# A change to a kernel

A Trainium2 kernel in Tile for eight cores. Each change is traced through the code before it is run; then its result is given, and at the end why.

## The inputs

From the reference program:

~~~python
kernel_name = 'mk_vit_tower_cls_d1_tok_img256_r4_d1f86f'
~~~

The reference program's inputs, by name, type and shape, before any split over the cores:

~~~text
x: bfloat16 [64, 64, 64, 1]
cls_tok: bfloat16 [1, 1, 64]
L0_tok_p_w: bfloat16 [3, 32]
L0_tok_p_b: bfloat16 [32]
L0_tok_fw1: bfloat16 [4, 32, 32, 12, 12, 2]
L0_tok_fw2: bfloat16 [4, 32, 32, 12, 12, 2]
L0_tok_w_w: bfloat16 [4, 32, 32]
L0_tok_w_b: bfloat16 [4, 32]
L0_tok_bn_g: bfloat16 [4, 32]
L0_tok_bn_b: bfloat16 [4, 32]
L0_tok_q_w: bfloat16 [32, 1]
L0_tok_q_b: bfloat16 [1]
L0_attn_kln_weight: bfloat16 [8, 1, 8]
L0_attn_kln_bias: bfloat16 [8, 1, 8]
L0_attn_vln_weight: bfloat16 [8, 1, 8]
L0_attn_vln_bias: bfloat16 [8, 1, 8]
L0_ffn_router_w: bfloat16 [8, 64]
L0_ffn_w1: bfloat16 [8, 64, 64]
L0_ffn_b1: bfloat16 [8, 64]
L0_ffn_w2: bfloat16 [8, 64, 64]
L0_ffn_b2: bfloat16 [8, 64]
~~~

## The kernel

This version passes the check below. Parts that the changes do not touch are left out, as marked.

~~~python
import numpy as np
import concourse.bass as bass
import concourse.tile as tile
from concourse import mybir
F16 = mybir.dt.float16
F32 = mybir.dt.float32
BF = mybir.dt.bfloat16
I32 = mybir.dt.int32
ALU = mybir.AluOpType
AF = mybir.ActivationFunctionType
AX = mybir.AxisListType
NTOT = 64.0 * 4096.0
KORD = [0, 3, 6, 9, 12, 1, 4, 7, 10, 2, 5, 8, 11]
def input_shard_spec():
    return {"x": (("core_a", "core_b", "hbm"), None, None, None)}
class _Pack:
    def __init__(self, dt):
        self.cols, self.at, self.n, self.dt = [], {}, 0, dt
    def add(self, name, a):
        a = np.asarray(a, np.float64)
        full = np.zeros((128, a.shape[1]))
        full[: a.shape[0]] = a
        self.at[name] = (self.n, a.shape[1], a.shape[0])
        self.n += a.shape[1]
        self.cols.append(full)
    def data(self):
        return np.ascontiguousarray(np.concatenate(self.cols, 1).astype(self.dt))
def _tables():
# ... lines 29 to 49 left out
    thy = 2 * np.pi * np.outer(ky, n) / 64
    zr = np.stack([np.cos(thy), -np.sin(thy)], 1) * 2 / 8
    zi = np.stack([np.sin(thy), np.cos(thy)], 1) * 2 / 8
    E2[0, :, :, 1], E2[0, :, :, 0] = zr, zi
    E2[1, :, :, 2], E2[1, :, :, 3] = zr, zi
    for r in (4, 6):
        E2[0, :, :, r], E2[1, :, :, r] = zr, zr
        E2[0, :, :, r + 1], E2[1, :, :, r + 1] = -zi, zi
    E2 = E2.reshape(48, 512)
    for t in range(2):
        E2d = np.zeros((128, 512))
        E2d[t * 64 : t * 64 + 48] = E2
        h.add(f"E2{t}", E2d)
    def basis(q, r):
        if r < 4:
            if r < 2:
                a = 2 * np.pi * 3 * q * n / 64
                return (np.cos(a) if r == 1 else -np.sin(a)) / 8
            k = 3 * (q + 1)
        else:
            k = 3 * q + (1 if r < 6 else 2)
        a = 2 * np.pi * k * n / 64
        return (np.cos(a) if r % 2 == 0 else np.sin(a)) / 8
    E1 = np.zeros((4, 8, 4, 4, 64))
    for q in range(4):
        for r in range(8):
            for y in range(4):
                E1[q, r, y, y] = basis(q, r) if q or r else 1.0
    h.add("E1", E1.reshape(128, 256))
    B3 = np.zeros((4, 8, 4, 2, 8, 64))
    for rp in range(4):
        for q in range(4):
            for r2 in range(2):
                for b in range(8):
                    B3[rp, b, q, r2, b] = basis(q, rp * 2 + r2)
    s.add("B3", B3.reshape(128, 1024))
    I = np.eye(128)
    S = np.eye(128, k=32)
    D0 = np.zeros((128, 128))
    D0[:32, :32] = np.eye(32)
    er.add("I", I)
    for nm, a in (("I2", 2 * I), ("NI2", -2 * I), ("S2", 2 * S), ("NS2", -2 * S), ("D0", D0), ("ND0", -D0)):
        h.add(nm, a)
    h.add("m4", np.kron(np.eye(4), np.ones((32, 1))))
    er.add("rep", np.tile(np.eye(32), (1, 4)))
    er.add("m128", np.kron(np.eye(4), np.ones((32, 32))))
    er.add("mp", np.kron(np.eye(2), np.kron(np.ones((32, 1)), np.eye(2))))
    er.add("rep2", np.tile(np.repeat(np.eye(32), 2, 1), (1, 2)))
    f.add("d32", np.tile(np.eye(32), (4, 1)))
    er.add("ytab", n[None] * np.ones((64, 1)))
    sel = np.zeros((8, 4, 2, 64))
    for p in range(4):
        for e in range(2):
            sel[p * 2 + e, p, e] = 1
    s.add("sel", sel.reshape(8, 512))
    s.add("dl", np.tile(np.eye(8).reshape(1, 64), (64, 1)))
    f.add("one", np.ones((128, 1)))
    f.add("rnb", np.full((8, 128), 1.0 / NTOT))
    f.add("lm", np.tile(np.eye(4), (4, 1)))
    f.add("eps", np.full((128, 1), 1e-5))
    f.add("onerow", np.ones((1, 128)))
    f.add("Sel2", np.tile(2 * np.eye(32), (4, 1)))
    f.add("Sel0", 128 * np.eye(32))
    g = n / 63.0
    feats = [np.broadcast_to(g[:, None], (64, 64)), np.broadcast_to(g[None], (64, 64)), np.ones((64, 64))]
    Gc = np.zeros((4, 4))
    for i in range(3):
        for j in range(3):
            Gc[i + 1, j + 1] = 8 * (feats[i] * feats[j]).sum()
    f.add("Gc", Gc)
    s.add("i4", np.kron(np.eye(4), np.ones((1, 8))))
    f.add("xcol", (n / 63.0)[:, None])
    f.add("kvm", np.kron(np.eye(8), np.ones((8, 8))) / 65.0)
    m7 = np.zeros((7, 4))
    m7[:4] = np.eye(4)
    m7[4:6] = 1 / 63.0
    m7[6] = 1
    f.add("m7", m7)
    U = np.zeros((64, 4))
    U[:, 0] = 1
    f.add("U", U)
    Sc = np.zeros((3, 4, 2, 3, 36, 8))
    for fi, ft in enumerate(feats):
        C = np.stack([c1.T @ ft, s1.T @ ft], 1)
        for q in range(4):
            for sg in range(2):
                for jm in range(3):
                    k = 3 * q + (jm if sg == 0 else (3, 2, 1)[jm])
                    Sc[fi, q, sg, jm] = (C[k].reshape(128) @ F2[:, sg * 36 : sg * 36 + 36])[:, None]
    Scc = Sc.reshape(12, 1728).astype(np.float16)
    rows = np.stack([np.tile(n, 64), np.repeat(n, 64), np.ones(4096)])
    rows = np.stack([rows, rows], 1)
    return er, h, f, s, Scc, rows
def kernel(tc, ins, outs, dbg=None):
    from contextlib import ExitStack
    with ExitStack() as ctx:
        _body(ctx, tc, ins, outs, dbg)
def _body(ctx, tc, ins, outs, dbg):
    import ml_dtypes
    nc = tc.nc
    out = outs[0]
    er, h, f, s, Scc, rows = _tables()
    ed = nc.inline_tensor(er.data(), name="tab_e")
    hd = nc.inline_tensor(h.data(), name="tab_h")
    fd = nc.inline_tensor(f.data(), name="tab_f")
    sd = nc.inline_tensor(s.data(), name="tab_s")
    scd = nc.inline_tensor(Scc, name="tab_sc")
    rowd = nc.inline_tensor(np.ascontiguousarray(rows.astype(ml_dtypes.bfloat16)), name="tab_rows")
    cp = ctx.enter_context(tc.tile_pool(name="const", bufs=1))
    wp = ctx.enter_context(tc.tile_pool(name="wpool", bufs=1))
    vp = ctx.enter_context(tc.tile_pool(name="vpool", bufs=2))
    sp = ctx.enter_context(tc.tile_pool(name="work", bufs=1))
    sm = ctx.enter_context(tc.tile_pool(name="small", bufs=1))
    pt = ctx.enter_context(tc.tile_pool(name="pst", bufs=2, space=bass.MemoryType.PSUM))
    pA = ctx.enter_context(tc.tile_pool(name="psA", bufs=2, space=bass.MemoryType.PSUM))
    pg = ctx.enter_context(tc.tile_pool(name="psg", bufs=3, space=bass.MemoryType.PSUM))
    pG = ctx.enter_context(tc.tile_pool(name="psG", bufs=1, space=bass.MemoryType.PSUM))
    mm = nc.tensor.matmul
    x = ins["x"]
    xT = cp.tile([64, 8, 64], BF, name="xT")
    nc.sync.dma_start(out=xT[:], in_=x[:, :, :, 0].rearrange("b x y -> x b y"))
    et = cp.tile([128, er.n], F16, name="et")
    nc.scalar.dma_start(out=et[:], in_=ed[:, :])
    ht = cp.tile([128, h.n], F16, name="ht")
    def H(nm, rows=None, base=0):
        tb, pk = (et, er) if nm in er.at else (ht, h)
        o, w, r = pk.at[nm]
        return tb[base : base + (rows or r), o : o + w]
    fw = [ins["L0_tok_fw1"], ins["L0_tok_fw2"]]
    raws = []
    def load_raw(l):
        raw = wp.tile([128, 2, 32, 72], BF, name="raw", bufs=1)
        for sg in range(2):
            for q in range(4):
                k0 = 3 * q if sg == 0 else 9 - 3 * q
                src = fw[sg][l, :, :, k0 : k0 + 3, :, :].rearrange("i o k y r -> i o (k y r)")
                nc.sync.dma_start(out=raw[q * 32 : q * 32 + 32, sg], in_=src)
        raws.append(raw)
    load_raw(0)
    pw = ins["L0_tok_p_w"]
    pb = ins["L0_tok_p_b"][:]
    liftr = cp.tile([16, 32], BF, name="liftr")
    for fi in range(4):
        src = pw[fi : fi + 1, :] if fi < 3 else pb.rearrange("(o c) -> o c", o=1)
        nc.gpsimd.dma_start(out=liftr[fi * 4 : fi * 4 + 4], in_=src.broadcast_to([4, 32]))
    wst = cp.tile([32, 4, 32], BF, name="wst")
    nc.scalar.dma_start(out=wst[:], in_=ins["L0_tok_w_w"].rearrange("l c d -> c l d"))
    Ssb = sp.tile([16, 1728], F16, name="Ssb", tag="Yt")
    nc.scalar.dma_start(out=Ssb[4:16], in_=scd[:, :])
    ft = cp.tile([128, f.n], F32, name="ft")
    nc.scalar.dma_start(out=ft[:], in_=fd[:, :])
    def Fc(nm):
        o, w, r = f.at[nm]
        return ft[:r, o : o + w]
    wblk = [wp.tile([128, 72, 128, 2], BF, name=f"wblk{i}") for i in range(2)]
    z0 = wblk[0][:].rearrange("p m o r -> p (m o r)").bitcast(F32)
    nc.gpsimd.memset(z0[:, 4608:9216], 0.0)
    nc.vector.memset(z0[:, 0:2304], 0.0)
    def prep_unit(l, sg, q, eng):
        wf = wblk[l % 2][:].rearrange("p m o r -> p m (o r)")[:, :, q * 64 : q * 64 + 64]
        rf = raws[l][:].rearrange("p s o m -> p s (o m)")[:, sg]
        if eng == "a":
            nc.scalar.activation(
                wf[q * 32 : q * 32 + 32, sg * 36 : sg * 36 + 36].rearrange("p m (o r) -> p m o r", r=2),
                rf[q * 32 : q * 32 + 32].rearrange("p (o m r) -> p m o r", o=32, r=2),
                AF.Copy,
            )
            return
        o_ = wf.bitcast(I32)[q * 32 : q * 32 + 32, sg * 36 : sg * 36 + 36]
        i_ = rf.bitcast(I32)[q * 32 : q * 32 + 32].rearrange("p (o m) -> p m o", o=32)
        (nc.vector if eng == "v" else nc.gpsimd).tensor_copy(o_, i_)
    warm = cp.tile([128, 1], F32, name="warm")
    nc.scalar.activation(warm[:], Fc("eps"), AF.Sqrt)
    Xsb = sp.tile([128, 2, 3, 12, 3, 8], F16, name="Xsb")
    Xg = Xsb[:].rearrange("p s j k t b -> p (s j k t) b")
    a0 = pg.tile([128, 8, 13], F32, name="g")
# ... lines 226 to 229 left out
    A0T = sp.tile([128, 8, 13], F16, name="A0T")
    nc.vector.tensor_copy(A0T[:], a0[:])
    nc.vector.memset(z0[:, 2304:4608], 0.0)
    def xstage(ps, bi, lt):
        F2 = H("F2")
        g = ps[:, bi, :].rearrange("p (g c) -> p g c", g=6)
        mm(g[:, 0], lt(0), F2[:, 0:36], start=True, stop=True)
        mm(g[:, 3], lt(1), F2[:, 36:72], start=True, stop=True)
        mm(g[:, 1:6:4], lt(5), F2, start=True, stop=True)
        mm(g[:, 2:5:2], lt(9), F2, start=True, stop=True)
    lift = cp.tile([16, 4, 32], BF, name="lift")
    nc.vector.tensor_tensor(
        out=lift[:], in0=liftr[:].unsqueeze(1).broadcast_to([16, 4, 32]),
        in1=Fc("lm").unsqueeze(2).broadcast_to([16, 4, 32]), op=ALU.mult,
    )
    for bp in range(4):
        ps = pg.tile([4, 2, 216], F32, name="g")
# ... lines 247 to 255 left out
    for c in range(4):
        ps = pg.tile([128, 432], F32, name="g")
        mm(ps[:], lift[:].rearrange("p g c -> p (g c)"), Ssb[:, c * 432 : c * 432 + 432], start=True, stop=True)
        (nc.scalar.copy if c % 2 else nc.vector.tensor_copy)(Xf[:, c * 432 : c * 432 + 432], ps[:])
    def p4v(ap):
        return ap.rearrange("p (g d t) -> p g d t", g=2, t=2)
    def dvw(ap):
        return ap.unsqueeze(1).unsqueeze(3).broadcast_to([ap.shape[0], 2, 32, 2])
    def mvw(ap):
        return ap.rearrange("p (g t) -> p g t", t=2).unsqueeze(2).broadcast_to([ap.shape[0], 2, 32, 2])
    wstf = wst[:].rearrange("c l d -> c (l d)")
    wrp = pg.tile([128, 2, 128], F32, name="g")
    mm(wrp[:, 0], H("rep")[0:32], wstf, start=True, stop=True)
    mm(wrp[:, 1], H("rep2")[0:32], wstf, start=True, stop=True)
    wst_b = cp.tile([128, 4, 32], BF, name="wst_b")
    nc.vector.tensor_copy(wst_b[:].rearrange("p l d -> p (l d)"), wrp[:, 0])
    wsf = cp.tile([128, 4, 32], F32, name="wsf")
    nc.vector.tensor_copy(wsf[:].rearrange("p l d -> p (l d)"), wrp[:, 1])
    wbs = cp.tile([128, 4, 128], BF, name="wbs")
    wb2 = cp.tile([128, 4, 4, 32], BF, name="wb2")
    wb4 = cp.tile([128, 4, 4, 32], BF, name="wb4")
    m128 = H("m128").rearrange("p (g d) -> p g d", g=4)
    for l in range(1):
        nc.vector.scalar_tensor_tensor(
            out=wb2[:, l], in0=wst_b[:, l].unsqueeze(1).broadcast_to([128, 4, 32]), scalar=2.0, in1=m128,
            op0=ALU.mult, op1=ALU.mult,
        )
        nc.vector.tensor_scalar(out=wb4[:, l], in0=wb2[:, l], scalar1=2.0, scalar2=None, op0=ALU.mult)
        nc.vector.tensor_tensor(out=p4v(wbs[:, l]), in0=dvw(wsf[:, l]), in1=mvw(H("mp")), op=ALU.mult)
    w0f = cp.tile([128, 4, 32], F32, name="w0f")
    nc.vector.memset(w0f[:], 0.0)
    nc.vector.tensor_scalar(out=w0f[0:32], in0=wst[:], scalar1=128.0, scalar2=None, op0=ALU.mult)
    for (sg, q), eng in zip([(0, 0), (0, 1), (0, 2), (0, 3), (1, 0), (1, 1), (1, 2), (1, 3)], "pvavvavv"):
        prep_unit(0, sg, q, eng)
    Ysb = sp.tile([128, 3, 8, 64], F16, name="Ysb")
    nc.gpsimd.memset(Ysb[:].rearrange("p j b m -> p (j b m)").bitcast(F32), 0.0)
    nc.sync.dma_start(out=ht[:], in_=hd[:, :])
    pwT = cp.tile([32, 4], BF, name="pwT")
    nc.sync.dma_start(out=pwT[:, 0:3], in_=pw.rearrange("f c -> c f"))
    nc.sync.dma_start(out=pwT[:, 3:4], in_=pb.rearrange("(c o) -> c o", o=1))
    gbrow = cp.tile([128, 2, 4, 32], BF, name="gbrow")
    for i, nm in enumerate(("g", "b")):
        nc.sync.dma_start(
            out=gbrow[:, i].rearrange("p l d -> p (l d)"),
            in_=ins["L0_tok_bn_" + nm].rearrange("(o l) d -> o (l d)", o=1).broadcast_to([128, 128]),
        )
    qrow = cp.tile([128, 32], BF, name="qrow")
    nc.sync.dma_start(out=qrow[:], in_=ins["L0_tok_q_w"].rearrange("d o -> o d").broadcast_to([128, 32]))
    qb = cp.tile([128, 1], BF, name="qb")
    nc.sync.dma_start(out=qb[:], in_=ins["L0_tok_q_b"][:].rearrange("(o d) -> o d", o=1).broadcast_to([128, 1]))
    raw_img = vp.tile([4, 2, 4096], BF, name="vs", bufs=1)
    for bg in range(2):
        nc.sync.dma_start(out=raw_img[:, bg], in_=x[bg * 4 : bg * 4 + 4].rearrange("b x y o -> b (x y o)"))
    img = vp.tile([128, 2, 4096], BF, name="v", bufs=1)
    nc.gpsimd.memset(img[:].rearrange("p g f -> p (g f)").bitcast(F32), 0.0)
    for bg in range(2):
        nc.vector.tensor_copy(
            img[0:4, bg].rearrange("p (y x) -> p y x", y=64), raw_img[:, bg].rearrange("p (x y) -> p y x", y=64)
        )
    nc.gpsimd.dma_start(out=img[4:7], in_=rowd[:, :, :])
    st = cp.tile([128, s.n], F16, name="st")
    def Sc_(nm):
        o, w, r = s.at[nm]
        return st[:r, o : o + w]
    hT = cp.tile([128, 5, 64], F32, name="hT")
    clsb = cp.tile([128, 64], BF, name="clsb")
    nc.sync.dma_start(out=clsb[:], in_=ins["cls_tok"].rearrange("a b c -> (a b) c").broadcast_to([128, 64]))
    lnp = cp.tile([128, 4, 64], BF, name="lnp")
    for i, nm in enumerate(("kln_weight", "kln_bias", "vln_weight", "vln_bias")):
        nc.sync.dma_start(
            out=lnp[:, i], in_=ins["L0_attn_" + nm].rearrange("h o d -> o (h d)").broadcast_to([128, 64])
        )
    rwT = cp.tile([64, 8], BF, name="rwT")
    nc.sync.dma_start(out=rwT[:], in_=ins["L0_ffn_router_w"].rearrange("e d -> d e"))
    w1 = cp.tile([64, 8, 64], BF, name="w1")
    nc.sync.dma_start(out=w1[:], in_=ins["L0_ffn_w1"].rearrange("e d f -> d e f"))
    w2 = cp.tile([128, 4, 64], BF, name="w2")
    nc.sync.dma_start(out=w2[:], in_=ins["L0_ffn_w2"].rearrange("(p e) f d -> (e f) p d", e=2))
    b1 = cp.tile([128, 4], BF, name="b1")
    nc.sync.dma_start(out=b1[:], in_=ins["L0_ffn_b1"].rearrange("(p e) f -> (e f) p", e=2))
    b1T = cp.tile([4, 128], BF, name="b1T")
    nc.sync.dma_start(out=b1T[:], in_=ins["L0_ffn_b1"].rearrange("(p e) f -> p (e f)", e=2))
    b2 = cp.tile([8, 64], BF, name="b2")
    nc.sync.dma_start(out=b2[:], in_=ins["L0_ffn_b2"][:, :])
    nc.sync.dma_start(out=st[:], in_=sd[:, :])
    load_raw(1)
    z1 = wblk[1][:].rearrange("p m o r -> p (m o r)").bitcast(F32)
    for i in range(4):
        nc.gpsimd.memset(z1[:, i * 2304 : i * 2304 + 2304], 0.0)
    pw7 = cp.tile([32, 7], BF, name="pw7")
    nc.vector.tensor_copy(pw7[:, 0:4], pwT[:, 0:1].broadcast_to([32, 4]))
    nc.vector.tensor_copy(pw7[:, 4:7], pwT[:, 1:4])
    p7 = pg.tile([7, 32], F32, name="g")
    mm(p7[:], pw7[:], wst_b[0:32, 0, :], start=True, stop=True)
    lsk = cp.tile([128, 128], F16, name="lsk")
    nc.vector.memset(lsk[:], 0.0)
    nc.vector.tensor_tensor(out=p4v(lsk[0:7]), in0=dvw(p7[:]), in1=mvw(Fc("m7")), op=ALU.mult)
    p4 = pg.tile([4, 32], F32, name="g")
    mm(p4[:], pwT[:], wst_b[0:32, 0, :], start=True, stop=True)
    Pf = cp.tile([4, 32], F32, name="Pf")
    nc.vector.tensor_copy(Pf[:], p4[:])
    T4 = cp.tile([64, 4], F32, name="T4")
    T4z = cp.tile([64, 4], F32, name="T4z")
    jk = sp.tile([64, 512], F32, name="jk", tag="ATsb")
# ... lines 360 to 364 left out
    nc.vector.scalar_tensor_tensor(
        out=jk[:].rearrange("p (b y) -> p b y", b=8), in0=xT[:], scalar=1.0 / 63, in1=H("ytab").unsqueeze(1).broadcast_to([64, 8, 64]), op0=ALU.mult, op1=ALU.mult, accum_out=T4[:, 2:3]
    )
    nc.vector.tensor_reduce(out=T4[:, 3:4], in_=xTf, axis=AX.X, op=ALU.add)
    nc.vector.tensor_tensor(out=T4[:, 1:2], in0=T4[:, 3:4], in1=Fc("xcol"), op=ALU.mult)
    nc.vector.tensor_copy(T4z[:, 1:4], T4[:, 1:4])
    g4 = pg.tile([4, 4], F32, name="g")
    mm(g4[:], Fc("U"), T4[:], start=True, stop=False)
    mm(g4[:], T4z[:], Fc("U"), start=False, stop=True)
    Gf = cp.tile([4, 4], F32, name="Gf")
    nc.vector.tensor_tensor(out=Gf[:], in0=g4[:], in1=Fc("Gc"), op=ALU.add)
    for l in range(1, 4):
        nc.vector.scalar_tensor_tensor(
            out=wb2[:, l], in0=wst_b[:, l].unsqueeze(1).broadcast_to([128, 4, 32]), scalar=2.0, in1=m128,
            op0=ALU.mult, op1=ALU.mult,
        )
        nc.vector.tensor_scalar(out=wb4[:, l], in0=wb2[:, l], scalar1=2.0, scalar2=None, op0=ALU.mult)
        nc.vector.tensor_tensor(out=p4v(wbs[:, l]), in0=dvw(wsf[:, l]), in1=mvw(H("mp")), op=ALU.mult)
    gq = cp.tile([128, 32], F32, name="gq")
    nc.vector.tensor_tensor(out=gq[:], in0=gbrow[:, 0, 3], in1=qrow[:], op=ALU.mult)
    gqd = cp.tile([128, 32], F32, name="gqd")
    nc.vector.tensor_tensor(out=gqd[:], in0=gq[:], in1=Fc("d32"), op=ALU.mult)
    wgq = cp.tile([128, 32], F32, name="wgq")
    nc.vector.tensor_tensor(out=wgq[:], in0=gq[:], in1=wsf[:, 3], op=ALU.mult)
    bq = cp.tile([128, 32], F32, name="bq")
    c0 = cp.tile([128, 1], F32, name="c0")
    nc.vector.scalar_tensor_tensor(
        out=bq[:], in0=gbrow[:, 1, 3], scalar=1.0, in1=qrow[:], op0=ALU.mult, op1=ALU.mult, accum_out=c0[:]
    )
    nc.vector.tensor_tensor(out=c0[:], in0=c0[:], in1=qb[:], op=ALU.add)
    gw = cp.tile([128, 4, 640], F16, name="gw")
    bT = cp.tile([64, 640], F16, name="bT")
    cT = cp.tile([8, 640], F16, name="cT")
    for t in (gw[:, :, 520:640], bT[:, 520:640], cT[:, 520:640]):
        nc.gpsimd.memset(t, 0.0)
    eng = {"n": 0}
    def evac(o_, i_, pat="va"):
        e = pat[eng["n"] % len(pat)]
        eng["n"] += 1
        if e == "v":
            nc.vector.tensor_copy(o_, i_)
        else:
            nc.scalar.activation(o_, i_, AF.Copy)
    def busy(n, after):
        with tc.issue_after(after):
            ps = pt.tile([128, 512], F32, name="t")
            for _ in range(n):
                mm(ps[:], H("I"), H("E20"), start=True, stop=True)
    def u_loop(l, v_cur, Zt, wsS, vs_old):
        vs = vs_old if vs_old is not None else vp.tile([128, 32, 256], F16, name="vs", bufs=1)
        ATsb = sp.tile([128, 2, 2, 13, 64], F16, name="ATsb", tag="ATsb")
        G = pG.tile([128, 128], F32, name="G")
        Asb = [vp.tile([128, 13, 2, 64], F16, name=f"Asb{bg}", bufs=1) for bg in range(2)]
        aps = {}
        def f1g(yg):
            c = yg // 4
            if yg % 4 == 0:
                for bg in range(2):
                    aps[bg] = pA.tile([128, 8, 52], F32, name="A")
            for bg in range(2):
                for h_ in range(2):
                    vb = vs[:, yg * 2 + h_, bg * 128 : bg * 128 + 128]
                    mm(aps[bg][:, (yg % 4) * 2 + h_, :], vb, F1, start=True, stop=True)
                    mm(
                        G[:], vb, vb, start=yg == 0 and bg == 0 and h_ == 0,
                        stop=yg == 15 and bg == 1 and h_ == 1,
                    )
                if yg % 4 == 3:
                    o_ = Asb[bg][:, :, :, c * 16 : c * 16 + 16].rearrange("p k s y -> p y s k")
                    i_ = aps[bg][:].rearrange("p i (y s k) -> p (i y) s k", y=2, s=2)
# ... lines 435 to 438 left out
        for yg in range(16):
            u = pg.tile([128, 2, 256], F32, name="g")
            for h_ in range(2):
                o = (yg * 2 + h_) * 128
                for bg in range(2):
                    mm(
                        u[:, h_, bg * 128 : bg * 128 + 128], v_cur[:, bg, o : o + 128], wsS[:],
                        start=h_ == 0 and bg == 0, stop=False,
                    )
            for h_ in range(2):
                mm(
                    u[:, h_], H("E1")[:, h_ * 128 : h_ * 128 + 128],
                    Zt[:, yg].rearrange("p g o t -> p (g o t)"), start=False, stop=h_ == 1,
                )
            o_, i_ = vs[:, yg * 2 : yg * 2 + 2], u[:]
            if yg % 2 == 0:
                nc.scalar.activation(o_, i_, AF.Relu)
            else:
                nc.vector.tensor_scalar(out=o_, in0=i_, scalar1=0.0, scalar2=None, op0=ALU.max)
            if vs_old is not None and yg in (0, 1, 4, 5):
                to_channels(vs_old, v_cur, [(2 + yg // 4, yg % 2)], "a" if yg % 2 else "v")
            if yg >= 2:
                f1g(yg - 2)
        f1g(14)
        f1g(15)
        for bg in range(2):
            for k0 in (0, 8):
                kn = min(8, 13 - k0)
                tp = pt.tile([128, 8, 128], F16, name="t")
# ... lines 468 to 475 left out
            for bp in range(2):
                ps = pg.tile([128, 2, 216], F32, name="g")
# ... lines 478 to 484 left out
        v_new = vp.tile([128, 2, 4096], F16, name="v", bufs=1)
        to_channels(vs, v_new, [(0, 0), (0, 1)], "va")
        return vs, G, v_new
    def to_channels(vs, v, parts, engs):
        for (c, bg), e in zip(parts, engs):
            tp = pt.tile([128, 8, 128], F16, name="t")
            for i in range(8):
                nc.tensor.transpose(tp[:, i, :], vs[:, c * 8 + i, bg * 128 : bg * 128 + 128], H("I"))
            o_, i_ = v[:, bg, c * 1024 : c * 1024 + 1024], tp[:].rearrange("p i f -> p (i f)")
            if e == "a":
                nc.scalar.activation(o_, i_, AF.Copy)
            else:
                nc.vector.tensor_copy(o_, i_)
    v_cur = img
    G = None
    for l in range(4):
        W = wblk[l % 2]
        Yt = sp.tile([128, 12, 128], F16, name="Yt", tag="Yt")
        hp = pg.tile([128, 32], F32, name="g")
        PP = sm.tile([128, 32], F32, name="PP")
# ... lines 505 to 508 left out
        else:
            Gm = sm.tile([128, 128], F32, name="Gm")
            nc.vector.tensor_tensor(out=p4v(Gm[:]), in0=p4v(G[:]), in1=mvw(H("mp")), op=ALU.mult)
            mm(hp[:], Gm[:], wsf[:, l], start=True, stop=True)
            nc.vector.tensor_tensor(out=PP[:], in0=hp[:], in1=wsf[:, l], op=ALU.mult)
            kk = 128
        rp = pG.tile([1, 64], F32, name="G", tag="G")
        if l == 3:
            to_channels(vs, v_new, [(c, bg) for c in range(1, 4) for bg in range(2)], "vavava")
        T3 = sm.tile([128, 3], F32, name="T3")
        def mix(j):
            yp = pg.tile([128, 2, 12, 16], F32, name="g")
            for sg in range(2):
                jm = j if sg == 0 else (0, 2, 1)[j]
                for ky in range(12):
                    m = sg * 36 + jm * 12 + ky
                    xx = Xsb[:, sg, jm, ky].rearrange("p t b -> p (t b)")
                    mm(yp[:, sg, ky, :], W[:, m, :, 0], xx[:, 8:24], start=True, stop=False)
                    mm(yp[:, sg, ky, :], W[:, m, :, 1], xx[:, 0:16], start=False, stop=True)
            evac(Ysb[:, j, :, 0:48], yp[:].rearrange("p s k (r b) -> p b (s k r)", b=8), "a")
        def tpose(j):
            tp = pt.tile([128, 8, 128], F16, name="t")
            for bp in range(4):
                nc.tensor.transpose(
                    tp[:, bp, :], Ysb[:, j, bp * 2 : bp * 2 + 2, :].rearrange("p b m -> p (b m)"), H("I")
                )
            nc.vector.tensor_copy(Yt[:, j * 4 : j * 4 + 4], tp[:, 0:4])
        def stat(j):
            V = pA.tile([128, 2, 12, 2, 8], F32, name="A")
            for sg in range(2):
                jm = j if sg == 0 else (0, 2, 1)[j]
                X1 = Xsb[:, sg, jm, :, 1:3, :]
                mm(V[:, sg, 1:12], wb2[:, l].rearrange("p g d -> p (g d)"), X1[:, 1:12], start=sg == 0, stop=False)
                mm(V[:, sg, 0], wb4[:, l].rearrange("p g d -> p (g d)"), X1[:, 0], start=False, stop=False)
            Yj = Ysb[:, j, :, 0:48].rearrange("p b m -> p m b")
            mm(V[:].rearrange("p s k r b -> p (s k r) b"), H("I"), Yj, start=False, stop=False)
            if j == 0:
                mm(V[:, 0, 0, 0, :], H("S2"), Ysb[:, 0, :, 24], start=False, stop=False)
                mm(V[:, 0, 0, 1, :], H("NS2"), Ysb[:, 0, :, 25], start=False, stop=False)
                mm(V[:, 0, 0, 0, :], H("D0"), Ysb[:, 0, :, 0], start=False, stop=False)
                mm(V[:, 0, 0, 1, :], H("ND0"), Ysb[:, 0, :, 1], start=False, stop=True)
            else:
                mm(V[:, 0, 0, 0, :], H("I2"), Ysb[:, j, :, 24], start=False, stop=False)
                mm(V[:, 0, 0, 1, :], H("NI2"), Ysb[:, j, :, 25], start=False, stop=True)
            jv = sm.tile([128, 48, 8], F16, name="jv")
            nc.vector.scalar_tensor_tensor(
                out=jv[:], in0=V[:].rearrange("p s k r b -> p (s k r) b"), scalar=1.0, in1=Yj,
                op0=ALU.mult, op1=ALU.mult, accum_out=T3[:, j : j + 1],
            )
        if l < 3:
            Zsb = sp.tile([128, 16, 4, 32, 2], F16, name="Zsb")
            Zt = sp.tile([128, 16, 4, 32, 2], F16, name="Zt")
            zf, ztf = (t[:].rearrange("p g b r t -> p g b (r t)").bitcast(F32) for t in (Zsb, Zt))
        def zstep(b):
            zp = pg.tile([128, 512], F32, name="g")
            for j in range(3):
                q0, qn = ((0, 256), (256, 128), (384, 128))[j]
                z_mm = mm(
                    zp[:, q0 : q0 + qn], Yt[:, j * 4 + b // 2, :], H(f"E2{b % 2}")[:, q0 : q0 + qn],
                    start=j == 0, stop=j == 2,
                )
            o_ = Zsb[:, :, b // 2, :, b % 2].rearrange("p g (r y) -> p r g y", r=8)
            i_ = zp[:].rearrange("p (r g y) -> p r g y", r=8, g=16)
            if b == 3:
                nc.vector.tensor_copy(o_, i_)
            else:
                nc.scalar.activation(o_, i_, AF.Copy)
            if b % 2:
                nc.vector.memset(Zsb[0:32, :, b // 2, 0:4, :], 1.0)
                nc.vector.transpose(ztf[:, :, b // 2, :], zf[:, :, b // 2, :])
            return z_mm.ins
        mix(0)
        mix(1)
# ... lines 582 to 595 left out
        yd = sm.tile([128, 2], F32, name="yd")
        nc.vector.tensor_reduce(out=yd[:, 0:1], in_=Ysb[:, 0, :, 0], axis=AX.X, op=ALU.add)
        nc.vector.tensor_reduce(out=yd[:, 1:2], in_=Xsb[:, 0, 0, 0, 1, :], axis=AX.X, op=ALU.add)
        with tc.high_priority(offset=400):
            mm(rp[:, 0:32], Fc("one")[0:kk], PP[0:kk], start=True, stop=False)
            mm(rp[:, 32:64], yd[0:32, 0:1], Fc("Sel0"), start=False, stop=False)
            mm(rp[:, 32:64], yd[:, 1:2], w0f[:, l], start=False, stop=False)
            for j in range(3):
                mm(rp[:, 0:32], T3[:, j : j + 1], Fc("Sel2"), start=False, stop=j == 2)
            mine = sm.tile([1, 64], F32, name="mine")
            nc.vector.tensor_copy(mine[:], rp[:])
        if l < 3:
            for b in range(2, 8):
                zi = zstep(b)
                busy(1 if b < 7 else 7, zi)
        every = sm.tile([8, 64], F32, name="every")
        with tc.collective(replica_groups=[list(range(8))], shared_outs=[every[:]], sems=1) as cc:
            (recv,) = cc.sems
            cc.remote_dma_broadcast_einops(every[:], mine[:], remote_sem=recv, repeat="R p f -> S (R p) f")
            cc.wait_inc(recv, 16, acquire=[every[:]])
        with tc.high_priority(offset=400):
            cb = pA.tile([128, 64], F32, name="A")
            cb_mm = mm(cb[:], Fc("rnb"), every[:], start=True, stop=True)
            mean = cb[:, 32:64]
            rs = sm.tile([128, 32], F32, name="rs")
            nc.scalar.activation(rs[:], mean, AF.Square)
            nc.vector.tensor_tensor(out=rs[:], in0=cb[:, 0:32], in1=rs[:], op=ALU.subtract)
            nc.scalar.activation(rs[:], rs[:], AF.Sqrt, bias=Fc("eps"))
            nc.vector.reciprocal(rs[:], rs[:])
        if l == 3:
            v_cur = v_new
            break
        busy(4, cb_mm.ins)
        with tc.high_priority(offset=400):
            sS = sm.tile([128, 32, 2], F16, name="sS")
            sX = sm.tile([128, 32, 2], F16, name="sX")
            def d2(ap):
                return ap.unsqueeze(2).broadcast_to([ap.shape[0], 32, 2])
            nc.vector.tensor_tensor(out=sS[:], in0=d2(rs[:]), in1=d2(gbrow[:, 0, l]), op=ALU.mult)
            nc.vector.tensor_tensor(out=sX[:], in0=d2(rs[:]), in1=d2(gbrow[:, 0, l]), op=ALU.mult)
            wsS = sm.tile([128, 128], F16, name="wsS")
            sSf = sS[:].rearrange("p d t -> p (d t)")
            nc.vector.tensor_tensor(
                out=wsS[:].rearrange("p (g m) -> p g m", g=2), in1=sSf.unsqueeze(1).broadcast_to([128, 2, 64]),
                in0=(lsk[:] if l == 0 else wbs[:, l]).rearrange("p (g m) -> p g m", g=2), op=ALU.mult,
            )
            mb = sm.tile([4, 32], F32, name="mb")
            nc.vector.tensor_tensor(out=mb[:], in0=mean[0:4], in1=sS[0:4, :, 0], op=ALU.mult)
            nc.vector.tensor_tensor(out=sX[0:4], in0=d2(gbrow[0:4, 1, l]), in1=d2(mb[:]), op=ALU.subtract)
        if True:
            for u, (sg, q) in enumerate([(a, b) for a in range(2) for b in range(4)]):
                prep_unit(l + 1, sg, q, "p")
        sXf = sX[:].rearrange("p d t -> p (d t)")
        for c in range(4):
            z_ = Zt[:, 4 * c : 4 * c + 4].rearrange("p g b o t -> p (g b) (o t)")
            nc.vector.tensor_tensor(out=z_, in0=z_, in1=sXf.unsqueeze(1).broadcast_to([128, 16, 64]), op=ALU.mult)
        if l + 2 < 4:
            load_raw(l + 2)
        if l > 0:
            v_cur = v_new
            with tc.issue_after(cb_mm.ins):
                to_channels(vs, v_cur, [(1, 0), (1, 1)], "aa")
        vs, G, v_new = u_loop(l, v_cur, Zt, wsS, vs if l > 0 else None)
        if dbg is not None:
            dbg(f"vs{l}", vs)
    jq = sm.tile([128, 32], F32, name="jq")
    acol = sm.tile([128, 3], F32, name="acol")
    nc.vector.scalar_tensor_tensor(
        out=jq[:], in0=rs[:], scalar=1.0, in1=gqd[:], op0=ALU.mult, op1=ALU.mult, accum_out=acol[:, 0:1]
    )
    Aq = sm.tile([128, 4], F16, name="Aq")
    nc.vector.tensor_scalar(out=Aq[:], in0=H("m4"), scalar1=acol[:, 0:1], scalar2=None, op0=ALU.mult)
    jw = sm.tile([128, 32], F32, name="jw")
    nc.vector.scalar_tensor_tensor(
        out=jw[:], in0=rs[:], scalar=1.0, in1=wgq[:], op0=ALU.mult, op1=ALU.mult, accum_out=acol[:, 1:2]
    )
    wa = sm.tile([128, 4], F16, name="wa")
    nc.vector.tensor_scalar(out=wa[:], in0=H("mp"), scalar1=acol[:, 1:2], scalar2=None, op0=ALU.mult)
    nc.vector.tensor_tensor(out=rs[:], in0=rs[:], in1=mean, op=ALU.mult)
    nc.vector.scalar_tensor_tensor(
        out=jq[:], in0=rs[:], scalar=1.0, in1=gq[:], op0=ALU.mult, op1=ALU.mult, accum_out=acol[:, 2:3]
    )
    ac = sm.tile([128, 1], F32, name="ac")
    nc.vector.tensor_tensor(out=ac[:], in0=c0[:], in1=acol[:, 2:3], op=ALU.subtract)
    yq = pg.tile([48, 3, 8, 4], F32, name="g")
# ... lines 681 to 683 left out
    Yp = sm.tile([48, 3, 32], F16, name="Yp")
    nc.vector.tensor_copy(Yp[:].rearrange("p j m -> p (j m)"), yq[:].rearrange("p j b q -> p (j b q)"))
    hps = [pA.tile([128, 4, 32], F32, name="A") for _ in range(2)]
    for bg in range(2):
        for yy in range(32):
            mm(hps[bg][:, :, yy], v_cur[:, bg, yy * 128 : yy * 128 + 128], wa[:], start=yy == 0, stop=False)
    zq = pg.tile([128, 128], F32, name="g")
    for rpi in range(4):
# ... lines 692 to 695 left out
    Zq = sm.tile([128, 2, 64], F16, name="Zq")
    nc.vector.tensor_copy(Zq[:].rearrange("p r y -> p (r y)"), zq[:])
    B3 = Sc_("B3").rearrange("p (r b x) -> p r b x", r=2, b=8)
    for b in range(8):
        for r2 in range(2):
            for y2 in range(2):
                mm(
                    hps[b // 4][y2 * 64 : y2 * 64 + 64, b % 4, :], B3[:, r2, b, :], Zq[:, r2, y2::2],
                    start=False, stop=b % 4 == 3 and r2 == 1,
                )
    nc.gpsimd.tensor_copy(hT[:, 4], clsb[:])
    for bg in range(2):
        hv = hps[bg][:].rearrange("p (g t) y -> p g t y", t=2)
        for y2 in range(2):
            for t in range(2):
# ... lines 711 to 715 left out
                else:
                    nc.vector.tensor_scalar(out=o_, in0=i_, scalar1=a_, scalar2=None, op0=ALU.add)
    if dbg is not None:
        dbg("hT", hT)
    def bc(ap, n):
        return ap.unsqueeze(2).broadcast_to([128, ap.shape[1], n])
    h40 = hT[:].rearrange("p k (h d) -> p (k h) d", d=8)
    mh = sm.tile([128, 40], F32, name="mh")
    nc.vector.tensor_reduce(out=mh[:], in_=h40, axis=AX.X, op=ALU.add)
    dd = sp.tile([128, 40, 8], F32, name="dd", tag="lnd")
# ... lines 726 to 728 left out
    d2 = sp.tile([128, 40, 8], F32, name="d2", tag="lnq")
    nc.scalar.activation(d2[:], dd[:], AF.Square)
    mh5 = mh[:].rearrange("p (k h) -> p k h", h=8)
    mu = sm.tile([128, 5], F32, name="mu")
    nc.vector.tensor_reduce(out=mu[:], in_=mh5, axis=AX.X, op=ALU.add)
    me = sm.tile([128, 5, 8], F32, name="me")
# ... lines 735 to 738 left out
    qv = sm.tile([128, 40], F32, name="qv")
    nc.vector.tensor_reduce(out=qv[:], in_=d2[:], axis=AX.X, op=ALU.add)
    sv = sm.tile([128, 40], F32, name="sv")
# ... lines 742 to 745 left out
    rt = sm.tile([128, 5], F32, name="rt")
    nc.vector.tensor_reduce(out=rt[:], in_=me[:], axis=AX.X, op=ALU.add)
    nc.scalar.activation(rt[:], rt[:], AF.Sqrt, scale=1.0 / 64, bias=Fc("eps"))
    fa = sm.tile([128, 5, 8], F32, name="fa")
# ... lines 750 to 753 left out
    nh = sp.tile([128, 5, 64], F16, name="nh")
# ... lines 755 to 758 left out
    r1 = sm.tile([128, 5], F32, name="r1")
    nc.vector.reciprocal(r1[:], rt[:])
    nmr = sm.tile([128, 5], F32, name="nmr")
    nc.vector.scalar_tensor_tensor(out=nmr[:], in0=mu[:], scalar=-1.0 / 64, in1=r1[:], op0=ALU.mult, op1=ALU.mult)
    kt = sp.tile([128, 5, 64], F16, name="kvh0")
    vt = sp.tile([128, 5, 64], F16, name="kvh1")
# ... lines 765 to 768 left out
    xah = sp.tile([128, 5, 64], F16, name="xah")
# ... lines 770 to 777 left out
    hx = sp.tile([128, 5, 64], F32, name="hx")
    nc.gpsimd.tensor_tensor(out=hx[:], in0=hT[:], in1=xah[:], op=ALU.add)
    KV = sp.tile([64, 8, 64], F16, name="KV")
    kvps = [pA.tile([64, 4, 64], F32, name="A") for _ in range(2)]
# ... lines 782 to 787 left out
    def transposeT(src, name):
        tp = pt.tile([64, 5, 128], F16, name="t")
        for i in range(5):
            nc.tensor.transpose(tp[:, i, :], src[:, i, :], H("I"))
        r = sp.tile([64, 5, 128], F16, name=name)
        nc.scalar.activation(r[:], tp[:], AF.Copy)
        return r
    xaT = transposeT(xah, "xaT")
    qm = sp.tile([64, 8, 8], F16, name="qm")
# ... lines 797 to 803 left out
    op_ = pg.tile([128, 5, 64], F32, name="g")
# ... lines 805 to 807 left out
    opc = pg.tile([8, 64], F32, name="g")
    for b in range(8):
        mm(opc[:], qm[:, b, :], KV[:, b, :], start=b == 0, stop=b == 7)
    h2 = sp.tile([128, 5, 64], F32, name="h2")
# ... lines 812 to 816 left out
    def p65(t):
        return t[:, 0:520].rearrange("p (b n) -> p b n", n=65)
    bs = sm.tile([128, 5, 6], F32, name="bs")
    bm = sm.tile([128, 5, 2], F32, name="bm")
# ... lines 821 to 824 left out
    r2_ = sm.tile([128, 5], F32, name="r2_")
    nc.scalar.activation(r2_[:], bm[:, :, 1], AF.Sqrt, bias=Fc("eps"))
    dummy = sm.tile([128, 1], F32, name="dummy")
    nc.scalar.activation(dummy[:], r2_[:, 0:1], AF.Exp)
    r3 = sm.tile([128, 5], F32, name="r3")
    nc.vector.reciprocal(r3[:], r2_[:])
    tnh = sp.tile([128, 5, 64], F16, name="tnh")
# ... lines 832 to 836 left out
    base = sp.tile([128, 5, 64], F16, name="base")
    nc.vector.tensor_tensor(out=base[:], in0=h2[:], in1=tnh[:], op=ALU.add)
    tp = pt.tile([64, 5, 128], F16, name="t")
    for i in range(5):
        nc.tensor.transpose(tp[:, i, :], tnh[:, i, :], H("I"))
    btp = pt.tile([64, 5, 128], F16, name="t")
# ... lines 843 to 846 left out
    tT = sp.tile([64, 5, 128], F16, name="tT")
    nc.vector.tensor_copy(tT[:], tp[:])
    lg = pg.tile([128, 5, 8], F32, name="g")
    for i in range(5):
        lg_ = mm(lg[:, i, :], tT[:, i, :], rwT[:], start=True, stop=True)
    mx = sm.tile([128, 5, 8], F32, name="mx")
    for i in range(5):
        nc.vector.max(out=mx[:, i, :], in_=lg[:, i, :])
    ee = sm.tile([128, 5, 8], F32, name="ee")
    nc.vector.tensor_tensor(out=ee[:], in0=lg[:], in1=mx[:, :, 0:1].broadcast_to([128, 5, 8]), op=ALU.subtract)
    ee_ = nc.scalar.activation(ee[:], ee[:], AF.Exp)
    mk = sm.tile([128, 5, 8], F32, name="mk")
    nc.vector.tensor_tensor(out=mk[:], in0=lg[:], in1=mx[:, :, 1:2].broadcast_to([128, 5, 8]), op=ALU.is_ge)
    b1f = sm.tile([128, 4], F32, name="b1f")
# ... lines 861 to 864 left out
    ss = sm.tile([128, 5], F32, name="ss")
    nc.vector.tensor_reduce(out=ss[:], in_=ee[:], axis=AX.X, op=ALU.add)
    s2_ = sm.tile([128, 5], F32, name="s2_")
# ... lines 868 to 870 left out
    cmb = sm.tile([128, 5, 8], F16, name="cmb")
# ... lines 872 to 874 left out
    gcl = pA.tile([128, 4, 8], F32, name="A")
    for p in range(4):
        w1p = w1[:, 2 * p : 2 * p + 2, :].rearrange("d e f -> d (e f)")
        hh = pg.tile([128, 512], F32, name="g") if p < 3 else pA.tile([128, 512], F32, name="A")
# ... lines 879 to 885 left out
    for p in range(4):
        gl = sp.tile([128, 512], F16, name=f"gl{p}", tag=f"gl{p}")
        nc.scalar.activation(gl[:], hhs[p][:], AF.Gelu, bias=b1f[:, p : p + 1])
        gls.append(gl)
    glc = sp.tile([128, 4, 8], F16, name="glc")
    with tc.issue_after(ee_.ins):
        nc.scalar.activation(glc[:], gcl[:], AF.Gelu)
    ctp = pt.tile([8, 5, 128], F16, name="t")
# ... lines 894 to 899 left out
    for p in range(4):
        if p in (0, 2):
            cbp = pt.tile([128, 8, 64], F32, name="t")
        elif p == 1:
            cbp = pG.tile([128, 8, 64], F32, name="G")
        else:
            cbp = pg.tile([128, 8, 64], F32, name="g")
        mm(cbp[:], sel[:, p * 128 : p * 128 + 128], p65(cT)[:, :, 1:65], start=True, stop=True)
        cbs.append(cbp)
    gcc = pg.tile([128, 4, 8], F32, name="g")
    for p in range(4):
        mm(gcc[:, p, :], sel[:, p * 128 : p * 128 + 128], p65(cT)[:, :, 0], start=p == 0, stop=p == 3)
    for p in range(4):
        o_, g_ = p65(gw[:, p])[:, :, 1:65], gls[p][:].rearrange("p (b x) -> p b x", b=8)
# ... lines 914 to 917 left out
        else:
            cs = sp.tile([128, 8, 64], F16, name=f"cs{p}")
            nc.scalar.activation(cs[:], cbs[p][:], AF.Copy)
            nc.vector.tensor_tensor(out=o_, in0=g_, in1=cs[:], op=ALU.mult)
    fo = pg.tile([128, 5, 64], F32, name="g")
    def tok(ap, i):
        return ap[:, i:640:5]
# ... lines 925 to 932 left out
    res = sp.tile([104, 320], BF, name="res")
    nc.vector.tensor_copy(res[:], fo[0:104].rearrange("p i d -> p (i d)"))
    ev = sp.tile([104, 8, 320], BF, name="ev", tag="Zt")
# ... lines 936 to 943 left out
~~~

## The check

Each version is built for the chip and then run in the instruction-level simulator with its race detector on. The run must end, and the outputs must be finite and agree with the reference within bounds. A version can fail by a data race, a semaphore race, a deadlock, NaN or inf, wrong values, a read of memory that it has not written, or a refusal by the build. The simulator fills memory that was never written with NaN and refuses most reads of bytes that still belong to an earlier tile. Tile gives a tile its slot at its first write; tiles of one tag take their slots in the order in which the code first writes them, while other ready work may be reordered; a deadlock over slots is found when the kernel is built.

## Change 1, to the kernel above

~~~diff
--- before.py
+++ after.py
@@ -137,7 +137,7 @@
                     k = 3 * q + (jm if sg == 0 else (3, 2, 1)[jm])
                     Sc[fi, q, sg, jm] = (C[k].reshape(128) @ F2[:, sg * 36 : sg * 36 + 36])[:, None]
     Scc = Sc.reshape(12, 1728).astype(np.float16)
-    rows = np.stack([np.tile(n, 64), np.repeat(n, 64), np.ones(4096)])
+    rows = np.stack([np.repeat(n, 64), np.tile(n, 64), np.ones(4096)])
     rows = np.stack([rows, rows], 1)
     return er, h, f, s, Scc, rows
 def kernel(tc, ins, outs, dbg=None):
@@ -303,15 +303,10 @@
     nc.sync.dma_start(out=qrow[:], in_=ins["L0_tok_q_w"].rearrange("d o -> o d").broadcast_to([128, 32]))
     qb = cp.tile([128, 1], BF, name="qb")
     nc.sync.dma_start(out=qb[:], in_=ins["L0_tok_q_b"][:].rearrange("(o d) -> o d", o=1).broadcast_to([128, 1]))
-    raw_img = vp.tile([4, 2, 4096], BF, name="vs", bufs=1)
-    for bg in range(2):
-        nc.sync.dma_start(out=raw_img[:, bg], in_=x[bg * 4 : bg * 4 + 4].rearrange("b x y o -> b (x y o)"))
     img = vp.tile([128, 2, 4096], BF, name="v", bufs=1)
     nc.gpsimd.memset(img[:].rearrange("p g f -> p (g f)").bitcast(F32), 0.0)
     for bg in range(2):
-        nc.vector.tensor_copy(
-            img[0:4, bg].rearrange("p (y x) -> p y x", y=64), raw_img[:, bg].rearrange("p (x y) -> p y x", y=64)
-        )
+        nc.sync.dma_start(out=img[0:4, bg], in_=x[bg * 4 : bg * 4 + 4].rearrange("b x y o -> b (x y o)"))
     nc.gpsimd.dma_start(out=img[4:7], in_=rowd[:, :, :])
     st = cp.tile([128, s.n], F16, name="st")
     def Sc_(nm):
@@ -410,7 +405,8 @@
             ps = pt.tile([128, 512], F32, name="t")
             for _ in range(n):
                 mm(ps[:], H("I"), H("E20"), start=True, stop=True)
-    def u_loop(l, v_cur, Zt, wsS, vs_old):
+    imv = img[:].rearrange("p g (x y) -> p g y x", y=64)
+    def u_loop(l, v_cur, Zt, wsS, vs_old, zscale):
         vs = vs_old if vs_old is not None else vp.tile([128, 32, 256], F16, name="vs", bufs=1)
         ATsb = sp.tile([128, 2, 2, 13, 64], F16, name="ATsb", tag="ATsb")
         G = pG.tile([128, 128], F32, name="G")
@@ -442,7 +438,8 @@
                 o = (yg * 2 + h_) * 128
                 for bg in range(2):
                     mm(
-                        u[:, h_, bg * 128 : bg * 128 + 128], v_cur[:, bg, o : o + 128], wsS[:],
+                        u[:, h_, bg * 128 : bg * 128 + 128],
+                        v_cur[:, bg, o : o + 128] if l else imv[:, bg, yg * 4 + h_ * 2 : yg * 4 + h_ * 2 + 2], wsS[:],
                         start=h_ == 0 and bg == 0, stop=False,
                     )
             for h_ in range(2):
@@ -455,6 +452,8 @@
                 nc.scalar.activation(o_, i_, AF.Relu)
             else:
                 nc.vector.tensor_scalar(out=o_, in0=i_, scalar1=0.0, scalar2=None, op0=ALU.max)
+            if yg in (1, 3, 5):
+                zscale(yg * 2 + 2, 4)
             if vs_old is not None and yg in (0, 1, 4, 5):
                 to_channels(vs_old, v_cur, [(2 + yg // 4, yg % 2)], "a" if yg % 2 else "v")
             if yg >= 2:
@@ -601,13 +600,14 @@
             mm(rp[:, 32:64], yd[0:32, 0:1], Fc("Sel0"), start=False, stop=False)
             mm(rp[:, 32:64], yd[:, 1:2], w0f[:, l], start=False, stop=False)
             for j in range(3):
-                mm(rp[:, 0:32], T3[:, j : j + 1], Fc("Sel2"), start=False, stop=j == 2)
+                rp_mm = mm(rp[:, 0:32], T3[:, j : j + 1], Fc("Sel2"), start=False, stop=j == 2)
             mine = sm.tile([1, 64], F32, name="mine")
             nc.vector.tensor_copy(mine[:], rp[:])
         if l < 3:
             for b in range(2, 8):
                 zi = zstep(b)
-                busy(1 if b < 7 else 7, zi)
+                if b in (3, 5, 7):
+                    busy(1 if b < 7 else 7, zi if b < 7 else rp_mm.ins)
         every = sm.tile([8, 64], F32, name="every")
         with tc.collective(replica_groups=[list(range(8))], shared_outs=[every[:]], sems=1) as cc:
             (recv,) = cc.sems
@@ -621,7 +621,8 @@
             nc.scalar.activation(rs[:], mean, AF.Square)
             nc.vector.tensor_tensor(out=rs[:], in0=cb[:, 0:32], in1=rs[:], op=ALU.subtract)
             nc.scalar.activation(rs[:], rs[:], AF.Sqrt, bias=Fc("eps"))
-            nc.vector.reciprocal(rs[:], rs[:])
+            if l == 3:
+                nc.vector.reciprocal(rs[:], rs[:])
         if l == 3:
             v_cur = v_new
             break
@@ -631,8 +632,8 @@
             sX = sm.tile([128, 32, 2], F16, name="sX")
             def d2(ap):
                 return ap.unsqueeze(2).broadcast_to([ap.shape[0], 32, 2])
-            nc.vector.tensor_tensor(out=sS[:], in0=d2(rs[:]), in1=d2(gbrow[:, 0, l]), op=ALU.mult)
-            nc.vector.tensor_tensor(out=sX[:], in0=d2(rs[:]), in1=d2(gbrow[:, 0, l]), op=ALU.mult)
+            nc.vector.tensor_tensor(out=sS[:], in0=d2(gbrow[:, 0, l]), in1=d2(rs[:]), op=ALU.divide)
+            nc.vector.tensor_tensor(out=sX[:], in0=d2(gbrow[:, 0, l]), in1=d2(rs[:]), op=ALU.divide)
             wsS = sm.tile([128, 128], F16, name="wsS")
             sSf = sS[:].rearrange("p d t -> p (d t)")
             nc.vector.tensor_tensor(
@@ -646,16 +647,18 @@
             for u, (sg, q) in enumerate([(a, b) for a in range(2) for b in range(4)]):
                 prep_unit(l + 1, sg, q, "p")
         sXf = sX[:].rearrange("p d t -> p (d t)")
-        for c in range(4):
-            z_ = Zt[:, 4 * c : 4 * c + 4].rearrange("p g b o t -> p (g b) (o t)")
-            nc.vector.tensor_tensor(out=z_, in0=z_, in1=sXf.unsqueeze(1).broadcast_to([128, 16, 64]), op=ALU.mult)
+        def zscale(g0, gn, Zt=Zt, sXf=sXf):
+            z_ = Zt[:, g0 : g0 + gn].rearrange("p g b o t -> p (g b) (o t)")
+            nc.vector.tensor_tensor(out=z_, in0=z_, in1=sXf.unsqueeze(1).broadcast_to([128, gn * 4, 64]), op=ALU.mult)
+        zscale(0, 2)
+        zscale(2, 2)
         if l + 2 < 4:
             load_raw(l + 2)
         if l > 0:
             v_cur = v_new
             with tc.issue_after(cb_mm.ins):
                 to_channels(vs, v_cur, [(1, 0), (1, 1)], "aa")
-        vs, G, v_new = u_loop(l, v_cur, Zt, wsS, vs if l > 0 else None)
+        vs, G, v_new = u_loop(l, v_cur, Zt, wsS, vs if l > 0 else None, zscale)
         if dbg is not None:
             dbg(f"vs{l}", vs)
     jq = sm.tile([128, 32], F32, name="jq")
~~~

### Trace

1. The diff by hunk.
   - `_tables`: the first two planes of `rows` swap; shape stays (3, 2, 4096).
   - Image load: `raw_img` (tag `vs`) and its two VectorE copies go; two `nc.sync` DMAs write `img[0:4, bg]` from `x`.
   - Before `u_loop`: new view `imv` of `img`; `u_loop` takes `zscale`.
   - u matmuls: at `l == 0` the stationary operand becomes `imv[:, bg, yg*4+h_*2 : +2]`.
   - In `u_loop`: `zscale(yg * 2 + 2, 4)` at yg 1, 3, 5, on `Zt` and `sX`.
   - `rp`: the last matmul is kept as `rp_mm`. `busy` runs only at b = 3, 5, 7, the last one after `rp_mm.ins` (tag `t`, PSUM).
   - `rs`: the reciprocal runs only for `l == 3`; `sS` and `sX` use `ALU.divide`.
   - The scaling loop becomes `zscale`, called with (0, 2) and (2, 2) before the loop.

2. Image layout. Before, the copy `"p (x y) -> p y x"` gave column f = y*64 + x, and `np.tile(n, 64)` at f is f % 64 = x. Now the DMA leaves f = x*64 + y, and `np.repeat(n, 64)` at f is f // 64 = x. So row 4 holds x and row 5 holds y in both versions. The weights go with that: `pw7[:, 4:7]` copies `pwT[:, 1:4]` (x grid, y grid, bias), and `m7[4:6] = 1 / 63.0`. Row 6 is ones either way. Does another place use `rowd`? The printed text shows one use, `img[4:7]`.

3. The stationary indices. `imv = img[:].rearrange("p g (x y) -> p g y x", y=64)`, with y step 1 and x step 64. The old slice started at o = (yg*2 + h_)*128, that is y = o/64 = yg*4 + h_*2, and held y2*64 + x for two y.
   - yg=0, h_=0: y 0..1; old columns 0..127.
   - yg=7, h_=1: y 30..31; old o = 1920 = 30*64.
   - yg=15, h_=1: y 62..63; the last element is 63*64 + 63 = 4095, inside the row.
   The new operand is [128, 2, 64], y outer and x inner, so output partition y2*64 + x is unchanged.

4. Is a two-level stationary pattern legal? It starts at partition 0 and dim 0 steps one row. Later dims are element steps of 1 and 64, inside one partition's row, which is what the Trainium skill's SBUF page asks of an engine operand. The column count is 128 and the type bf16, as before. The fast weight load accepts column steps between -1,023 and 1,024, and 64 lies inside; how it chunks a two-level pattern the Trainium skill does not say. Multi-level moving operands appear in the printed code (`X1[:, 1:12]`), but the printed stationary ones are two-dimensional, so a builder refusal remains a small open risk rather than a shown fault.

5. Who writes `img` before the first read? `nc.gpsimd.memset(img...)` writes all 128 partitions, then the sync DMAs write 0..3 and the gpsimd DMA 4..6. The DMAs overlap the memset and come after it in program order, so Tile makes them wait; between themselves the two sync DMAs write disjoint columns of partitions 0..3, and the gpsimd DMA writes other partitions. The types match: `raw_img` was BF and filled by the same sync queue, which cannot cast, so `x` is bf16. Both sides are [4, 4096]. Partitions 7..127 keep zeros, and `lsk` has zero rows there.

6. Could the sync queue now stall in a cycle? The `img` DMA waits for a GpSimd memset, which follows the `z0` and `Ysb` memsets and `prep_unit(0, 0, 0, "p")`. That unit needs `raws[0]`, loaded by the first sync DMAs, ahead in the queue. The later sync loads (`clsb`, `st`, `load_raw(1)`) queue behind, and the memset depends on none of them. The chain ends.

7. The removed block. `raw_img` occupied tag `vs` (16 KiB per partition, 2*4096*2), the same as `vs` at 32*256*2, so the slot keeps its size. The waits that went were the copy's on the DMA and `vs`'s on the copies' release; nothing else used `raw_img`. Tag `v` is reused by `v_new` after the l=0 matmuls. For `l >= 1` the conditional selects `v_cur`, so `imv` is not read after `img` is released.

8. `zscale` coverage. Before the loop: groups 0..1 and 2..3. In it: yg=1 gives 4..7, yg=3 gives 8..11, yg=5 gives 12..15. Each group is scaled once. Does a matmul read an unscaled group? `Zt[:, yg]` is read at the top of trip yg: group 4 at trip 4 (scaled in trip 1), group 8 at trip 8 (trip 3), group 12 at trip 12 (trip 5). All writes precede their reads in program order, so Tile orders them as RAW. With gn=2 the view is [128, 8, 64] against `broadcast_to([128, 8, 64])`; with gn=4 it is 16.

9. Lifetimes for the delayed scaling. `Zt` and `sX` have one slot each. The next `sX` and `Zsb`/`Zt` of layer l+1 come after `u_loop` in code, and these reads complete without anything from l+1. `Zt=Zt, sXf=sXf` bind the current layer's tiles at definition. On VectorE each new call follows the trip's relu, or comes just before `to_channels`; neither it nor they wait on the other in a circle, since `zscale` needs only `Zt` and `sX`.

10. Division. `rs` after Sqrt is sqrt(var + eps). `in0 = gbrow`, `in1 = rs`, op divide: g / sqrt(var + eps), operands in the right order. `mb` is mean * `sS`, as before, and `sX[0:4]` is b minus that. Other readers of `rs` (`jq`, `jw`, `rs*mean`) sit after the loop and follow the l=3 break, where the reciprocal still runs. Is divide available on VectorE? The Trainium skill's VectorE page describes hardware divide ALU ops behind Reciprocal; it does not spell out a tensor_tensor divide. Both inputs start at partition 0, so no quadrant hazard. With eps the divisor is positive unless the variance was already negative, which would equally have broken the old Sqrt.

11. `busy` after `rp_mm.ins`. `rp_mm` is bound in the `j` loop on each layer, so the name exists; `.ins` is used the same way on `cb_mm`. Can it deadlock over tag `t`? The b=7 tile is first written after `rp_mm`. Then `rp_mm` must not need a later `t` tile. It needs `T3`, `PP`, `yd`: these come from `stat`, `mix` and `hp`, with `V` in `psA`, `rp` in `psG`. All are traced before it; `tpose` tiles are earlier in the tag. The calls between `mix(1)` and `yd` are left out, but they precede `rp_mm` in code. Later `t` users (`busy(4)`, `to_channels`) belong after the collective. So the edge points backward and no circle forms.

12. Dropping `busy` at b=2, 4, 6 removes only filler matmuls whose tiles nobody reads. No data wait rested on them.

13. Weighing. No faulty value, order or lifetime was found. The riskiest new access is the strided stationary read of `img`; its values are closed by `imv[:, bg, yg * 4 + h_ * 2 : yg * 4 + h_ * 2 + 2]` matching the swapped `rows`. What remains open is builder acceptance of that operand and of `ALU.divide`. The forecast is that this version passes.

Verdict before the run: it passes the check (chance of passing: 87 in 100).

### Result

The version was refused by the build.

~~~text
AssertionError: matmul: the stationary operand (lhsT) lowers to [[8192, 128], [1, 2], [64, 64]], which must be a [K, M] pattern with exactly one free dimension (got 3 dims including the partition dim); slice or rearrange lhsT so its free dims merge (the compiler back end: "RHS AP can only have one free dimension")
~~~

## Trying a fix

The message rejects a stationary operand lowered to `[[8192, 128], [1, 2], [64, 64]]`. 8192 is the row of `img`, 2*4096 elements; `[1, 2]` is two y values and `[64, 64]` is 64 x values. The change's `imv[:, bg, yg * 4 + h_ * 2 : yg * 4 + h_ * 2 + 2]` brings this about at `l == 0`. With x-major columns the address is x*64 + y, so the second y starts 1 element after the first, not 64*64, and the two dims cannot merge. Step 4 left this open. A repair has to supply one free dim per stationary operand and still put y2*64 + x on the output partitions. One matmul per y does so, writing partitions `y2 * 64` to `y2 * 64 + 63`. Reordering `img` would bring back the removed copy. The other printed stationary operands have one free dim.

~~~diff
--- before.py
+++ after.py
@@ -438,9 +438,11 @@
                 o = (yg * 2 + h_) * 128
                 for bg in range(2):
-                    mm(
-                        u[:, h_, bg * 128 : bg * 128 + 128],
-                        v_cur[:, bg, o : o + 128] if l else imv[:, bg, yg * 4 + h_ * 2 : yg * 4 + h_ * 2 + 2], wsS[:],
-                        start=h_ == 0 and bg == 0, stop=False,
-                    )
+                    for y2 in range(1 if l else 2):
+                        mm(
+                            u[:, h_, bg * 128 : bg * 128 + 128] if l
+                            else u[y2 * 64 : y2 * 64 + 64, h_, bg * 128 : bg * 128 + 128],
+                            v_cur[:, bg, o : o + 128] if l else imv[:, bg, yg * 4 + h_ * 2 + y2], wsS[:],
+                            start=h_ == 0 and bg == 0, stop=False,
+                        )
             for h_ in range(2):
                 mm(
~~~

`imv[:, bg, y]` lowers to 128 rows and one free dim `[64, 64]`. Each half sets `start` at `h_ == 0 and bg == 0`; the two clear quadrants 0-1 and 2-3 of the bank, so neither clears the other's written-bits, and the `E1` matmuls accumulate on both. The `B3` matmuls already write 64-partition halves. The new risk is the build's or simulator's handling of split starts; `ALU.divide` and the moved `busy` have not yet been seen to pass. Passing remains likely. Chance of passing: 86 in 100.

The patched version stopped with an error in the simulator.

~~~text
concourse.bass_interp.WorkerFailure: Worker process crashed during simulation: 1 (exit code 1), 2 (exit code 1), 3 (exit code 1), 4 (exit code 1), 5 (exit code 1), 6 (exit code 1), 8 (exit code 1)
Worker 1 raised NotImplementedError: DVE TensorTensor wait:S[Activation_88]>=19 out=[dt.float16@sS_652_set:[[64, 128], [1, 64]]] in=[dt.bfloat16@gbrow_257_set:[[256, 128], [1, 32], [0, 2]], dt.float32@rs_643_set:[[32, 128], [1, 32], [0, 2]]] op=AluOpType.divide  update:S[DVE_88]++1 layer=timed_kernel: divide has no VectorE implementation on trn2 (neuron-cc rejects it); use GpSimd
(The other workers' errors are in this exception's `raised`, and on stderr.)
~~~

### A second try, on top of the first

The run shows the first fault gone: the build accepts the split stationary operand, and a second fault that it hid now shows. Worker 1 raised NotImplementedError on a VectorE TensorTensor writing `sS` from `gbrow` and `rs`: divide has no VectorE implementation on trn2. That is the change's `ALU.divide` for `sS`; the `sX` line carries the same op. Both run at `l` 0 to 2, where the change also skips the reciprocal. Step 10 left this op open. A repair has to supply g / sqrt(var + eps) without that op. The message offers GpSimd, but that would put both products behind GpSimd's queue with an untried op and mixed types. VectorE's `reciprocal` already serves `l == 3`, so it is made unconditional and both lines multiply. These lines alone are the fault; the rest of the change stays.

~~~diff
--- before.py
+++ after.py
@@ -624,6 +624,5 @@
             nc.vector.tensor_tensor(out=rs[:], in0=cb[:, 0:32], in1=rs[:], op=ALU.subtract)
             nc.scalar.activation(rs[:], rs[:], AF.Sqrt, bias=Fc("eps"))
-            if l == 3:
-                nc.vector.reciprocal(rs[:], rs[:])
+            nc.vector.reciprocal(rs[:], rs[:])
         if l == 3:
             v_cur = v_new
@@ -635,6 +634,6 @@
             def d2(ap):
                 return ap.unsqueeze(2).broadcast_to([ap.shape[0], 32, 2])
-            nc.vector.tensor_tensor(out=sS[:], in0=d2(gbrow[:, 0, l]), in1=d2(rs[:]), op=ALU.divide)
-            nc.vector.tensor_tensor(out=sX[:], in0=d2(gbrow[:, 0, l]), in1=d2(rs[:]), op=ALU.divide)
+            nc.vector.tensor_tensor(out=sS[:], in0=d2(gbrow[:, 0, l]), in1=d2(rs[:]), op=ALU.mult)
+            nc.vector.tensor_tensor(out=sX[:], in0=d2(gbrow[:, 0, l]), in1=d2(rs[:]), op=ALU.mult)
             wsS = sm.tile([128, 128], F16, name="wsS")
             sSf = sS[:].rearrange("p d t -> p (d t)")
~~~

The reciprocal and both multiplies are ops that the passing kernel ran, and `rs` holds 1 / sqrt(var + eps) again before `sS` and `sX` read it. No `ALU.divide` remains in the printed text, and no tile or slot is added. The simulator stopped before the `l == 0` u matmuls, so the split starts, the x-major `img` and the in-loop `zscale` are still unrun. Their indices and write order agree on paper, so passing is likely. Chance of passing: 90 in 100.

The patched version passed the check.

The patched version passed the simulator check; it was not run on a chip. The run confirms that the split u matmuls and the multiply by the reciprocal are accepted together and give values within bounds. No run tested `zscale` in the loop or the moved `busy` calls alone. The patch cures both faults. It gives up the divide and the skipped reciprocal at `l` 0 to 2, and issues 128 image matmuls at `l == 0` instead of 64. No other printed place needs mending.

## Why change 1 failed

The rule that decides the refusal comes from the build's message: a matmul's stationary operand must have exactly one free dimension. Two free dims like these, with counts of 2 and 64, merge only if the outer step equals the inner step times its count. Before the change, the slice `v_cur[:, bg, o : o + 128]` met the rule, because in the y-major copy its 128 columns are one run of step 1.

The refusal hid a second fault. Its rule comes from the simulator's message on the `TensorTensor`: the op `divide` has no VectorE implementation on trn2, and neuron-cc rejects it. The earlier kernel took a `reciprocal` and multiplied.

On a chip. The build refuses this version, so no program exists and nothing reaches a chip.

The trace in hindsight. Step 4 went wrong. It asked whether a two-level stationary pattern is legal, then leaned on the general access-pattern rule ("Later dims are element steps of 1 and 64, inside one partition's row"). That rule settles which partitions and bytes are addressed; it does not settle what a weight load accepts. The step left the refusal as "a small open risk", and step 13 kept that weighting.

The printed code pointed the other way. Multi-dimensional stationary operands are flattened first: `lift[:].rearrange("p g c -> p (g c)")`, `wb2[:, l].rearrange("p g d -> p (g d)")`, and likely `w1p`, whose matmul is in lines left out. `W[:, m, :, 0]` is strided but has one free dim. Unflattened patterns such as `X1[:, 1:12]` are moving operands.

Step 10 left the divide open in the same way. Divide ALU ops behind the Reciprocal instruction do not show that a `tensor_tensor` can divide, and the printed kernel has no divide before the change. That was the second fault. The index arithmetic of steps 2, 3 and 8 holds, but it could reach neither fault.

To carry over. When a change replaces a matmul's contiguous stationary slice by a rearranged view, write out its [step, count] list and check that everything after the partition dim merges into one free dim. Neither a legal partition step nor a multi-level moving operand elsewhere shows that it is accepted. When a change gives an engine an op that it did not run before, count acceptance as a separate risk: a related instruction on that engine does not show it, and a refusal by the build can hide it.
